# A change to a kernel

A Trainium2 kernel in raw Bass. Each change is traced through the code before it is run; then its result is given, and at the end why.

## The inputs

From the reference program:

~~~python
kernel_name = 'mk_decoder_preln_d2_seqx_r8_4beb38'
~~~

The reference program's inputs, by name, type and shape:

~~~text
x: float32 [4, 256, 256]
ctx_512: float32 [4, 1601, 64]
L0_attn_Wk: float32 [256, 256]
L0_attn_Wv: float32 [256, 256]
L0_attn_Wr: float32 [256, 256]
L0_attn_Wo: float32 [256, 256]
L0_attn_time_decay: float32 [16, 16]
L0_attn_time_first: float32 [16, 16]
L0_xattn_Wq: float32 [2048, 256]
L0_xattn_w_kc_q: float32 [16, 128, 192]
L0_xattn_w_kc_kv: float32 [16, 128, 64]
L0_xattn_W_qr: float32 [16, 192, 64]
L0_xattn_W_kr: float32 [16, 64, 64]
L0_xattn_Wo: float32 [256, 2048]
L0_ffn_gate_weight: float32 [8, 256]
L0_ffn_w1: float32 [8, 256, 256]
L0_ffn_w2: float32 [8, 256, 256]
L1_attn_w_qkv: float32 [3072, 256]
L1_attn_w_o: float32 [256, 2048]
L1_attn_qn_g: float32 [128]
L1_attn_qn_b: float32 [128]
L1_attn_kn_g: float32 [128]
L1_attn_kn_b: float32 [128]
L1_xattn_Wq: float32 [256, 256]
L1_xattn_Wkv_expand: float32 [512, 64]
L1_xattn_Wout: float32 [256, 256]
L1_ffn_router_w: float32 [16, 256]
L1_ffn_router_bias: float32 [16]
L1_ffn_Wu: float32 [16, 256, 128]
L1_ffn_Wg: float32 [16, 256, 128]
L1_ffn_Wd: float32 [16, 128, 256]
L1_ffn_Su: float32 [1, 256, 256]
L1_ffn_Sg: float32 [1, 256, 256]
L1_ffn_Sd: float32 [1, 256, 256]
~~~

## The kernel

This version passes the check below. Parts that the changes do not touch are left out, as marked.

~~~python
from contextlib import ExitStack
import numpy as np
import concourse.bass as bass
from concourse import mybir
P = 128
F32 = mybir.dt.float32
F32R = mybir.dt.float32r
BF16 = mybir.dt.bfloat16
U32 = mybir.dt.uint32
IndirectOffsetOnAxis = bass.IndirectOffsetOnAxis
ALU = mybir.AluOpType
ACT = mybir.ActivationFunctionType
AX = mybir.AxisListType.X
LN_EPS = 1e-5
B, T, C = 4, 256, 256
NT = B * T // P
KC = C // P
# ... lines 18 to 25 left out
E0, E1 = 8, 16
CAP0 = 160
SLOTS0 = E0 * CAP0
# ... lines 29 to 34 left out
class PsumBanks:
# ... lines 36 to 54 left out
    def filled(self, key):
        return self.filled_sem, self.jobs[key][0] + 1
    def emptied(self, key):
        by, n = self.jobs[key][1:3]
        return self.emptied_sem[by], n
    def take(self, key, by):
        self.taken[by] += 1
        assert self.jobs[key][1:3] == (by, self.taken[by]), (key, self.jobs[key], self.taken)
        return self.bank(key)
def decoder(nc, x, ctx_512, L0_attn_Wk, L0_attn_Wv, L0_attn_Wr, L0_attn_Wo, L0_attn_time_decay, L0_attn_time_first,
# ... lines 65 to 69 left out
    with ExitStack() as ctx:
# ... lines 71 to 73 left out
        def sem(name):
            return ctx.enter_context(nc.semaphore(name))
        X = sb("X", [P, NT, C])
# ... lines 77 to 84 left out
        def at(name, offset, shape, dt=F32):
            size = int(np.prod(shape[1:])) * 4
            assert offset + size <= room, (name, offset + size, room)
            return nc.alloc_sbuf_tensor_at(name, shape, dt, offset=arena + offset)
        HN_AT, HT_AT = at("HN", 168192, [P, NT, C]), at("HT", 176384, [P, KC, NT * P])
        HN_3, HT_3 = at("HN_3", 126976, [P, NT, C]), at("HT_3", 135168, [P, KC, NT * P])
        HN, HT = [HN_AT] * 6, [HT_AT] * 6
        HN[2], HT[2] = HN_3, HT_3
# ... lines 93 to 95 left out
        r_w = at("r_w", 0, [P, KC, B * T])
        r_wv = at("r_wv", 8192, [P, KC, B * T])
        r_sig = at("r_sig", 16384, [P, KC, B * T])
        r_num = at("r_num", 24576, [P, KC, B * T])
        r_den = at("r_den", 32768, [P, KC, B * T])
        r_decay = at("r_decay", 40960, [P, KC, B * T])
        r_ones = at("r_ones", 49152, [P, B * T])
# ... lines 103 to 105 left out
        KVR = at("KVR", 91168, [P, B, LT, D])
# ... lines 107 to 129 left out
        QALL = at("QALL", 0, [P, PAIRS, B, 2, T], F32R)
# ... lines 131 to 141 left out
        CTX = at("CTX", 151744, [P, PAIRS, B * T])
        CTXL = at("CTXL", 151744, [P, PAIRS, B * T], F32R)
        UL = at("UL", 184576, [P, PAIRS, C], F32R)
        g_nat = at("g_nat", 34816, [E0, C])
        g_T = at("g_T", 35840, [P, KC, E0])
        f_w1 = at("f_w1", 0, [P, E0, KC, C])
        f_w2 = at("f_w2", 16384, [P, E0, KC, C])
# ... lines 149 to 152 left out
        f_b = at("f_b", 40448, [P, NT, E1])
        f_v = at("f_v", 41472, [P, NT, E1])
        f_oh = at("f_oh", 42496, [P, NT, E1])
        f_oh2 = at("f_oh2", 43520, [P, NT, E1])
# ... lines 157 to 163 stand in the diff
        f_idx = at("f_idx", 46912, [P, NT], U32)
        f_xT = at("f_xT", 47104, [P, KC, SLOTS0])
        f_hT = at("f_hT", 57344, [P, 2, KC * CAP0])
        f_yg = at("f_yg", 159744, [P, NT, C])
        f_xg = at("f_xg", 168192, [P, SLOTS0 // P, C])
# ... lines 169 to 171 left out
        QKT = at("QKT", 0, [P, 20, B * T])
# ... lines 173 to 196 left out
        y_lat = at("y_lat", 159744, [P, B * 2, D])
# ... lines 198 to 202 left out
        y_latT = at("y_latT", 138240, [D, B, T])
        y_hm = at("y_hm", 142336, [P, 2])
        y_kr = at("y_kr", 86016, [P, KC, B * T])
        y_km = [at("y_km0", 94208, [P, 2, B * T]), at("y_km1", 18432, [P, 2, B * T])]
        y_q = at("y_q", 143360, [P, KC, B * T])
        PAD = 32
        y_v = at("y_v", 184576, [P, B, 2, H, PAD])
        y_ax = [at("y_ax0", 176384, [P, 2, B * T]), at("y_ax1", 151552, [P, 2, B * T])]
# ... lines 211 to 230 left out
        e_idx = at("e_idx", 53568, [P, 2 * NT], U32)
        e_qu = at("e_qu", 53632, [P, 2 * NT], U32)
# ... lines 233 to 238 left out
        e_ids = at("e_ids", 54144, [P, 32], U32)
        e_ef = at("e_ef", 54272, [P, 32])
        e_eid = at("e_eid", 54400, [P, 32], U32)
# ... lines 242 to 245 left out
        e_hs = at("e_hs", 102400, [P, 2, B * T])
# ... lines 247 to 254 left out
        xs1 = nc.dram_tensor("token_rows_6", [B * T, C], F32, kind="Internal").ap()
        ys1 = nc.dram_tensor("tile_results_6", [TILES1 * P, C], F32, kind="Internal").ap()
        filled = sem("bank_filled")
        emptied = {"act": sem("bank_emptied_by_act"), "dve": sem("bank_emptied_by_dve"),
                   "act_turned": sem("turned_bank_emptied_by_act"),
                   "dve_shared": sem("shared_bank_emptied_by_dve")}
        banks = PsumBanks(PS, filled, emptied)
# ... lines 262 to 272 left out
        moe0_loaded = sem("moe0_weights_loaded")
# ... lines 274 to 276 left out
        lat_loaded = sem("latent_weights_loaded")
        km_ready = sem("masked_keys_ready")
        v_cleared = sem("padded_values_cleared")
        wo_padded = sem("latent_output_weights_padded")
        moe1_loaded = sem("moe1_weights_loaded")
# ... lines 282 to 290 stand in the diff
        res_back = [sem(f"token_results_loaded_{t}") for t in range(NT)]
        router_loaded = sem("router_loaded")
        xs1_stored = sem("token_rows_stored")
        choice_ready = sem("two_choices_ready")
        onehot_ready = sem("slot_one_hots_ready")
# ... lines 296 to 309 left out
        hn_ready = sem("normalised_tiles")
# ... lines 311 to 365 left out
        UNITS = B * PAIRS
# ... lines 367 to 404 left out
        NEXT0 = [range(GROUP0[e] + 1 if e else 0, GROUP0[min(e + 1, E0 - 1)] + 1) for e in range(E0)]
# ... lines 406 to 417 left out
        def _(pe):
            def begin(key, by):
                ps = banks.claim(key, by)
                if banks.earlier(key) is not None:
                    pe.wait_ge(*banks.emptied(banks.earlier(key)))
                return ps
            def mm(o, a, b, start=True, stop=True, **kw):
                return nc.tensor.matmul(o, a, b, start=start, stop=stop, **kw)
            def turn(key, by, parts):
                ps = begin(key, by)
                c = 0
                for a in parts:
                    r, w = a.shape
                    last = nc.tensor.transpose(ps[0:w, c:c + r], a, ident[0:r, 0:r])
                    c += r
                last.then_inc(filled, 1)
            def turn_x(k, halves=range(2)):
                for g in halves:
                    pe.wait_ge(hn_ready, NT * k + 4 * (g + 1))
# ... lines 437 to 605 left out
            def turned_scores(u, blocks):
# ... lines 607 to 610 left out
                for lt in blocks:
# ... lines 612 to 614 left out
                    mm(ps, KL[b % 2][0:68, lt * P:lt * P + w], QM[u % 2][0:68, :], False, True).then_inc(st_full, 1)
            def context(u, blocks):
# ... lines 617 to 619 left out
                for lt in blocks:
# ... lines 621 to 623 left out
                    for h in range(2):
                        last = mm(CTX_BANK[h * D:(h + 1) * D, 0:T], KVR[0:w, b, lt, :],
                                  PW[c][0:w, j * HALF + h * T:j * HALF + (h + 1) * T], lt == 0, lt == LT - 1)
                    if j == 1 or lt == LT - 1:
                        last.then_inc(ctx_part, 1)
            def weight_sums(u):
                pe.wait_ge(acc_step, ADDS * (u + 1))
                ps = st_begin("sums", u)
                for h in range(2):
                    last = mm(ps[h * D:(h + 1) * D, 0:T], ones[:, 0:D], WS[u % 2][:, h * T:(h + 1) * T])
# ... lines 634 to 666 left out
            def attended(t):
# ... lines 668 to 677 left out
                ps = begin(("xo", t), "dve")
                split_product(ps[:, 0:C], [(context_high(b, p)[:, at_:at_ + P], CTXL[:, p, t * P:(t + 1) * P],
                                            weights_high(p), UL[:, p, :]) for p in range(PAIRS)]).then_inc(filled, 1)
            def turn_half(g):
                pe.wait_ge(hn_ready, NT * 2 + 4 * (g + 1))
                for kc in range(KC):
                    turn(("ht", 2, g, kc), "act" if g or kc else "dve",
                         [HN[2][:, 4 * g + i, kc * P:(kc + 1) * P] for i in range(4)])
            def logits0(g):
                for kc in range(KC):
                    pe.wait_ge(*banks.emptied(("ht", 2, g, kc)))
                ps = begin(("logits0", g), "dve")
                for i in range(4):
                    t = 4 * g + i
                    for kc in range(KC):
                        last = mm(ps[:, i * E0:(i + 1) * E0], HT[2][:, kc, t * P:(t + 1) * P], g_T[:, kc, :], kc == 0, kc == KC - 1)
                last.then_inc(filled, 1)
            def rank0():
                pe.wait_ge(mask_ready, NT - 1)
                ps = begin("rank0", "dve")
# ... lines 698 to 705 stand in the diff
                if e >= 1:
                    pe.wait_ge(*banks.emptied(("xg", GROUP0[e] - 1))) if GROUP0[e] else None
                if e == 0:
                    pe.wait_ge(experts_loaded, 32)
                ps = begin(("u0", e), "act")
                for it in range(KC):
                    for kc in range(KC):
                        last = mm(ps[:, it * CAP0:(it + 1) * CAP0], f_w1[:, e, kc, it * P:(it + 1) * P],
                                  f_xT[:, kc, e * CAP0:(e + 1) * CAP0], kc == 0, kc == KC - 1)
                last.then_inc(filled, 1)
            def down0(e):
                pe.wait_ge(*banks.emptied(("u0", e)))
                ps = begin(("d0", e), "dve")
                for i in range(2):
                    for it in range(KC):
                        o = it * CAP0 + i * CAP0 // 2
                        last = mm(ps[0:CAP0 // 2, i * C:(i + 1) * C], f_hT[:, e % 2, o:o + CAP0 // 2], f_w2[:, e, it, :],
                                  it == 0, it == KC - 1)
                last.then_inc(filled, 1)
            def qkv_weights(kc, groups=range(6)):
                pe.wait_ge(gqa_loaded, 32)
                for g in groups:
                    turn(("awT", kc, g), "act", [a_nat[:, 4 * g + i, kc * P:(kc + 1) * P] for i in range(4)])
            for t in range(2):
                attended(t)
            weight_sums(UNITS - 1)
            for t in range(2, 6):
# ... lines 733 to 739 stand in the diff
            pe.wait_ge(*banks.emptied(("gT", 1)))
            logits0(0)
            qkv_weights(0, range(0, 4))
            turn_half(1)
# ... lines 744 to 750 stand in the diff
                if e < E0:
                    for g in NEXT0[e]:
                        slots_turned(g)
                    up0(e)
# ... lines 755 to 758 left out
            def qkv(n):
                t, g = n // 6, n % 6
                ps = begin(("qkv", t, g), "dve" if g < 5 else "act")
                for kc in range(KC):
                    last = mm(ps, HT[3][:, kc, t * P:(t + 1) * P], a_wT[:, kc, g * HALF:(g + 1) * HALF], kc == 0, kc == 1)
                last.then_inc(filled, 1)
            def qk_turn(n):
                pe.wait_ge(qk_ready, n + 1)
                turn(("qkT", n), "act", [a_m1[:, n % 6, i * P:(i + 1) * P] for i in range(4)])
# ... lines 768 to 775 left out
            def softmax_units(tag, units, turnable, score, use):
                for k in range(len(units) + 4):
                    if k < len(units):
                        score(k, units[k])
                    if 3 <= k < len(units) + 3:
                        m = k - 3
                        pe.wait_ge(*turnable(m))
                        for kb in range(units[m][-1] + 1):
                            turn((tag, "pt", m, kb), "dve" if kb else "act_turned",
# ... lines 785 to 790 left out
            def mask(ps, st, heads):
                diagonal = ps[:, 0:heads * P * (st + 1)].rearrange("p (h k) -> p h k", h=heads)[:, :, st * P:(st + 1) * P]
                mm(diagonal, s_identb[:, :], s_maskb[:, :].unsqueeze(1).to_broadcast([P, heads, P]), True, False,
                   skip_group_check=True)
            def a_score(n, unit):
# ... lines 796 to 798 left out
                for i in range(st + 1):
                    ps = begin(("a", "s", n, i), "act")
                    heads = 4 // (st + 1)
                    mask(ps, st, heads)
                    for j in range(heads):
                        h = 4 * g + i * 2 + j
                        last = mm(ps[:, j * nk:(j + 1) * nk], QKT[:, h, tok], QKT[:, H + g, 2 * b * P:2 * b * P + nk], False,
                                  j == heads - 1, skip_group_check=True)
                    last.then_inc(filled, 1)
            def a_use(n, unit):
                b, g, st = unit
                ps = begin(("a", "o", n), "dve")
                for kb in range(st + 1):
                    last = mm(ps, a_v[:, 2 * b + kb, g * P:(g + 1) * P], s_pt[:, n % 2, kb, :], kb == 0, kb == st)
                last.then_inc(filled, 1)
            def latents():
                pe.wait_ge(lat_loaded, 16 * (4 + B))
                turn("ykvT", "act", [y_wkv[:, i, :] for i in range(4)])
                for g in range(2):
                    turn(("ylat", g), "act", [y_lat[:, 4 * g + i, :] for i in range(4)])
                turn("ywqT", "act", [y_wq[:, ot, kc * P:(kc + 1) * P] for kc in range(KC) for ot in range(KC)])
                for ct in range(KC):
                    for g in range(2):
                        pe.wait_ge(*banks.emptied(("ylat", g)))
                        ps = begin(("yk", ct, g), "act")
                        mm(ps, y_kvT[:, ct * P:(ct + 1) * P], y_latT[:, 2 * g:2 * g + 2, :]).then_inc(filled, 1)
                for b in range(B):
# ... lines 826 to 895 left out
            def rank1():
# ... lines 897 to 900 left out
                mm(ps[:, P:2 * P], ones[:, :], both).then_inc(filled, 1)
# ... lines 902 to 921 left out
            def tile_down(j):
                pe.wait_ge(*banks.emptied(("eh", j)))
                ps = begin(("ey", j), "act")
                mm(ps[:, 0:C], e_hT[:, j % 2, :], m_wd[:, bass.ds(of_tile[j], 1), :]).then_inc(filled, 1)
# ... lines 926 to 958 left out
        def _(act):
            steps = [0]
            def link(ins):
                steps[0] += 1
                ins.then_inc(act_step, 1)
                act.wait_ge(act_step, steps[0])
            def copy_out(key, dst, src=None):
                ps = banks.take(key, "act")
                act.wait_ge(*banks.filled(key))
                nc.scalar.activation(dst, src(ps) if src else ps, ACT.Copy).then_inc(emptied["act"], 1)
# ... lines 969 to 1076 left out
            def context_out(u):
                b, p = divmod(u, PAIRS)
                act.wait_ge(ctx_part, CHUNKS * (u + 1))
                nc.scalar.activation(CTX[:, p, b * T:(b + 1) * T], CTX_BANK[:, 0:T], ACT.Copy).then_inc(ctx_read, 1)
            def high_part(u):
                b, p = divmod(u, PAIRS)
                act.wait_ge(norm_done, u + 1)
                nc.scalar.activation(context_high(b, p), CTX[:, p, b * T:(b + 1) * T], ACT.Copy).then_inc(ch_ready, 1)
# ... lines 1085 to 1100 left out
            copy_out(("gT", 0), g_T[:, 0, :], lambda ps: ps[:, 0:E0])
            copy_out(("gT", 1), g_T[:, 1, :], lambda ps: ps[:, 0:E0])
            deviations(2, 1)
            for g in range(4):
                copy_out(("awT", 0, g), a_wT[:, 0, g * HALF:(g + 1) * HALF])
            for kc in range(KC):
                heads_out(2, 1, kc)
            for g in range(4, 6):
                copy_out(("awT", 0, g), a_wT[:, 0, g * HALF:(g + 1) * HALF])
            act.wait_ge(e_shift, 1)
            nc.scalar.activation(f_e[:, :, 0:E0], f_b[:, :, 0:E0], ACT.Exp).then_inc(e_exp, 1)
            for g in range(6):
                copy_out(("awT", 1, g), a_wT[:, 1, g * HALF:(g + 1) * HALF])
            for g in range(8):
# ... lines 1115 to 1122 stand in the diff
                    act.wait_ge(*banks.filled(("d0", e - 2)))
                nc.scalar.activation(f_hT[:, e % 2, :], ps[:, 0:KC * CAP0], ACT.Gelu).then_inc(emptied["act"], 1)
            for g in range(2):
                deviations(3, g)
            ht_out(3)
            ended(act, 3)
            def qk_out(n):
                t, g = n // 5, n % 5
                copy_out(("qkT", n), QKT[:, 4 * g:4 * g + 4, t * P:(t + 1) * P])
# ... lines 1132 to 1138 left out
            for n in range(5 * NT + 4):
# ... lines 1140 to 1151 left out
                if n % 5 == 0 and n >= 5 and n <= 5 * NT:
                    copy_out(("qkv", n // 5 - 1, 5), a_v[:, n // 5 - 1, :])
# ... lines 1154 to 1156 left out
            def softmax_units(tag, units, base_n, scale):
                for k in range(len(units) + 3):
                    if k >= 3:
# ... lines 1160 to 1163 left out
                        ps = banks.take(key, "act_turned")
                        act.wait_ge(*banks.filled(key))
                        nc.scalar.activation(s_pt[:, m % 2, 0, :], ps, ACT.Copy).then_inc(emptied["act_turned"], 1)
                    if k < len(units):
# ... lines 1168 to 1173 left out
                        for i in range(4 // per):
                            ps = banks.take((tag, "s", k, i), "act")
# ... lines 1176 to 1183 left out
            copy_out("ykvT", y_kvT[:, :], lambda ps: ps[0:D, :])
            for g in range(2):
                copy_out(("ylat", g), y_latT[:, 2 * g:2 * g + 2, :], lambda ps: ps[0:D, :])
            copy_out("ywqT", y_wqT[:, :, :])
            for ct in range(KC):
                for g in range(2):
                    copy_out(("yk", ct, g), y_kr[:, ct, g * HALF:(g + 1) * HALF])
            act.wait_ge(v_cleared, 1)
            for b in range(B):
                copy_out(("yv", b), y_v[:, b, :, :, 0:16], lambda ps: ps.rearrange("p (k h d) -> p k h d", k=2, h=H))
# ... lines 1194 to 1235 left out
        def _(dve):
            steps = [0]
            def link(ins):
                steps[0] += 1
                ins.then_inc(dve_step, 1)
                dve.wait_ge(dve_step, steps[0])
            V = nc.vector
            def copy_out(key, dst, src=None):
                ps = banks.take(key, "dve")
                dve.wait_ge(*banks.filled(key))
                V.tensor_copy(dst, src(ps) if src else ps).then_inc(emptied["dve"], 1)
            def normalise(k, g, before=None):
# ... lines 1248 to 1260 left out
                for t in tiles:
                    V.tensor_scalar(HN[k][:, t, :], X[:, t, :], mv[:, t, 0:1], rstd[:, t:t + 1],
                                    ALU.subtract, ALU.mult).then_inc(hn_ready, 1)
# ... lines 1264 to 1266 left out
            def added(tag):
                def add(t):
# ... lines 1269 to 1275 left out
            def residual(key, t):
                ps = banks.take(key, "dve")
                dve.wait_ge(*banks.filled(key))
                V.tensor_tensor(X[:, t, :], X[:, t, :], ps[:, 0:C], ALU.add).then_inc(emptied["dve"], 1)
# ... lines 1280 to 1289 left out
            for ct in range(KC):
# ... lines 1291 to 1300 left out
                V.tensor_tensor_scan(r_num[:, ct, :], r_decay[:, ct, :], r_wv[:, ct, :], 0.0, ALU.mult, ALU.add).then_inc(scan_step, 1)
                V.tensor_tensor_scan(r_den[:, ct, :], r_decay[:, ct, :], r_w[:, ct, :], 0.0, ALU.mult, ALU.add).then_inc(scan_step, 1)
# ... lines 1303 to 1309 left out
            for g in range(2):
                for kc in range(KC):
# ... lines 1312 to 1314 left out
                    V.tensor_tensor(z_HTl[:, g, kc, :], ps, z_HTh[:, g, kc, :].bitcast(F32), ALU.subtract).then_inc(emptied["dve"], 1)
# ... lines 1316 to 1340 left out
            for n in range(2 * PAIRS):
                if n + 1 < 2 * PAIRS:
                    rotate(n + 1)
                if n == 2 * PAIRS - 2:
                    for q in range(4):
# ... lines 1346 to 1349 left out
                        V.tensor_tensor(KL[0][0:D, cols], ps[0:D, 0:w], KH[0][0:D, cols].bitcast(F32),
                                        ALU.subtract).then_inc(emptied["dve"], 1)
                if n < 2 * PAIRS - 1:
                    lows(n)
            def keys(b, q):
# ... lines 1355 to 1357 left out
                V.tensor_tensor(KL[b % 2][0:D, cols], st_bank("keys", b, q)[0:D, 0:w], KH[b % 2][0:D, cols].bitcast(F32),
                                ALU.subtract).then_inc(kl_ready, 1)
            def maxima(n):
# ... lines 1361 to 1365 left out
                V.tensor_reduce(pm[u % 2][:, :, i // 3, i % 3], src, AX, ALU.max).then_inc(nat_read, 1)
            def tail_maxima(u):
# ... lines 1368 to 1371 left out
                V.tensor_reduce(pm[u % 2][:, :, :, 3], src, AX, ALU.max).then_inc(tail_read, 1)
            def all_maxima(u):
# ... lines 1374 to 1377 left out
                V.tensor_reduce(nm[u % 2][:, :].rearrange("p (h s) -> p h s", h=2), pm[u % 2][:, :, :, :], AX, ALU.max,
                                negate=True).then_inc(mx_ready, 1)
            def maximum_rows(u):
# ... lines 1381 to 1383 left out
                V.tensor_tensor(QM[u % 2][64:68, :].rearrange("p (j t) -> p j t", j=4),
                                st_bank("maxima", u)[0:4, 0:P].unsqueeze(1).to_broadcast([4, 4, P]),
                                ident[0:4, 0:4].unsqueeze(2).to_broadcast([4, 4, P]), ALU.mult).then_inc(qm_ready, 1)
            def normalised(u):
                b, p = divmod(u, PAIRS)
                dve.wait_ge(sum_full, u + 1)
                sums = st_bank("sums", u)[:, 0:T]
# ... lines 1391 to 1393 left out
                out_ = CTX[:, p, b * T:(b + 1) * T]
                V.tensor_tensor(out_, out_, sums, ALU.mult).then_inc(norm_done, 1)
            def low_part(u):
                b, p = divmod(u, PAIRS)
                dve.wait_ge(ch_ready, u + 1)
                V.tensor_tensor(CTXL[:, p, b * T:(b + 1) * T], CTX[:, p, b * T:(b + 1) * T], context_high(b, p).bitcast(F32),
                                ALU.subtract).then_inc(cl_ready, 1)
            def weights_low_part(p):
                dve.wait_ge(uh_ready, p + 1)
                V.tensor_tensor(UL[:, p, :], U[:, p, :], weights_high(p).bitcast(F32), ALU.subtract).then_inc(ul_ready, 1)
# ... lines 1404 to 1435 left out
            def attended(t):
# ... lines 1437 to 1439 left out
                if t == 6:
                    copy_out(("ht", 2, 0, 0), HT[2][:, 0, 0:HALF])
# ... lines 1442 to 1444 left out
            def bcast(a, n):
                return a.unsqueeze(2).to_broadcast([P, a.shape[1], n])
            def first_choice(tiles, E, src, dst, m):
                v = f_v[:, tiles, 0:E]
                link(V.tensor_reduce(f_mx[:, m, tiles], src[:, tiles, 0:E], AX, ALU.max))
                link(V.tensor_tensor(v, src[:, tiles, 0:E], bcast(f_mx[:, m, tiles], E), ALU.is_equal))
# ... lines 1451 to 1457 stand in the diff
                copy_out(("logits0", g), f_l[:, tiles, 0:E0], lambda ps: ps[:, 0:4 * E0].rearrange("p (t e) -> p t e", t=4))
                dve.wait_ge(*banks.emptied(("logits0", g)))
                first_choice(tiles, E0, f_l, f_oh, 0)
                for t in range(1, 5) if g == 0 else range(5, NT):
                    dve.wait_ge(mask_ready, t - 1) if t > 1 else None
                    V.tensor_tensor(f_pre[:, t, 0:E0], f_pre[:, t - 1, 0:E0], f_oh[:, t - 1, 0:E0], ALU.add).then_inc(mask_ready, 1)
            V.tensor_tensor(f_b[:, :, 0:E0], f_l[:, :, 0:E0], bcast(f_mx[:, 0, :], E0), ALU.subtract).then_inc(e_shift, 1)
            ps = banks.take("rank0", "dve")
            rank = ps[:, 0:NT * E0].rearrange("p (t e) -> p t e", t=NT)
            dve.wait_ge(*banks.filled("rank0"))
            link(V.tensor_scalar(f_v[:, :, 0:E0], rank, float(CAP0), float(1 << 16), ALU.is_ge, ALU.mult))
            dve.wait_ge(slots_cleared, 1)
            V.tensor_tensor(f_v[:, :, 0:E0], f_v[:, :, 0:E0], rank, ALU.add).then_inc(emptied["dve"], 1)
            dve.wait_ge(*banks.emptied("rank0"))
            link(V.tensor_tensor(f_v[:, :, 0:E0], f_v[:, :, 0:E0], f_base[:, :].unsqueeze(1).to_broadcast([P, NT, E0]), ALU.add))
# ... lines 1473 to 1478 stand in the diff
            def weigh(key, n, e):
                ps = banks.take(key, "dve")
                dve.wait_ge(*banks.filled(key))
                if n >= 2:
                    dve.wait_ge(*banks.emptied((key[0], n - 2, key[2])))
                for tt in range(2):
                    t = 4 * (n % 2) + 2 * key[2] + tt
                    ins = V.scalar_tensor_tensor(X[:, t, :], ps[:, tt * C:(tt + 1) * C], f_comb[:, t, e:e + 1], X[:, t, :],
                                                 ALU.mult, ALU.add)
                ins.then_inc(emptied["dve"], 1)
            def centre(kc):
                for g in range(5):
                    dve.wait_ge(*banks.emptied(("awT", kc, g)))
                for h in (0, 10):
                    qk = a_wT[:, kc, h * P:(h + 10) * P].rearrange("p (h d) -> p h d", d=P)
                    mu = a_mu[:, kc, h:h + 10]
                    link(V.tensor_reduce(mu, qk, AX, ALU.add))
                    link(V.tensor_scalar(mu, mu, 1.0 / P, None, ALU.mult))
                    link(V.tensor_tensor(qk, qk, mu.unsqueeze(2).to_broadcast([P, 10, P]), ALU.subtract))
                    yield
            def result(t):
                dve.wait_ge(res_back[t], 16)
                V.scalar_tensor_tensor(X[:, t, :], f_yg[:, t, :], f_mx[:, 2, t:t + 1], X[:, t, :],
                                       ALU.mult, ALU.add).then_inc(res_added, 1)
                dve.wait_ge(res_added, t + 1)
            for kc in range(KC):
# ... lines 1505 to 1513 stand in the diff
                    if e >= 4:
                        dve.wait_ge(res_sent[(e - 1) % 3], 16 * ((e - 1) // 3))
                    V.tensor_copy(f_y[:, (e - 1) % 3, :], ps[0:CAP0 // 2, :]).then_inc(emptied["dve"], 1)
            normalise(3, 0, result)
# ... lines 1518 to 1520 left out
            def table(a):
                return a.unsqueeze(1).to_broadcast([P, 4, a.shape[1]])
            def m1_of(n):
                return a_m1[:, n % 6, :].rearrange("p (h d) -> p h d", h=4)
            def parts(n):
                i, s = n % 5 // 4, n // 5 % 2
                key = ("qkv", n // 5, n % 5)
                ps = banks.take(key, "dve")
# ... lines 1529 to 1538 left out
                V.tensor_reduce(a_ss[:, n % 4, :], a_sq[:, n % 2, :].rearrange("p (h d) -> p h d", h=4), AX,
                                ALU.add).then_inc(emptied["dve"], 1)
# ... lines 1541 to 1551 left out
            def softmax_units(tag, units, base_n, scale, after):
                for k in range(len(units) + 4):
                    if k < len(units):
                        per, nk = heads_in_bank(tag, units[k]), P * (units[k][-1] + 1)
                        for i in range(4 // per):
                            key = (tag, "s", k, i)
                            dve.wait_ge(*banks.filled(key))
                            ins = V.tensor_reduce(s_mx[:, k % 3, i * per:(i + 1) * per],
                                                  banks.bank(key)[:, 0:per * nk].rearrange("p (h k) -> p h k", h=per), AX, ALU.max)
# ... lines 1561 to 1566 left out
                    if 3 <= k < len(units) + 3 and units[k - 3][-1]:
# ... lines 1568 to 1570 left out
                        copy_out((tag, "pt", m, 1), s_pt[:, m % 2, 1, :])
                    if k >= 4:
                        after(k - 4, units[k - 4])
            def a_after(n, unit):
                b, g, st = unit
                copy_out(("a", "o", n), QKT[:, 4 * g:4 * g + 4, (2 * b + st) * P:(2 * b + st + 1) * P])
# ... lines 1577 to 1579 left out
            def y_after(n, unit):
                b, ct, hg, st = unit
                copy_out(("y", "o", n), y_ax[ct][:, hg, (2 * b + st) * P:(2 * b + st + 1) * P], lambda ps: ps[:, 0:P])
# ... lines 1583 to 1585 left out
            copy_out(("ht", 5, 1, 0), HT[5][:, 0, HALF:2 * HALF])
# ... lines 1587 to 1603 left out
            V.tensor_tensor(e_any[:, :, :].rearrange("p e t -> p t e"), e_oh[:, 0, :, :], e_oh[:, 1, :, :], ALU.add).then_inc(choice_ready, 1)
# ... lines 1605 to 1607 left out
            for half in range(2):
                V.tensor_tensor(half_of(f_e, half), logits[half], bcast(half_of(f_mx[:, 0, :], half), E1),
                                ALU.subtract).then_inc(emptied["dve_shared"], 1)
# ... lines 1611 to 1615 left out
            V.tensor_tensor(flat(e_rank), flat(e_incl), ps[:, 0:P], ALU.add).then_inc(emptied["dve"], 1)
# ... lines 1617 to 1634 left out
            for k in range(2):
                V.tensor_tensor(e_B[:, NT * k:NT * (k + 1), :], bcast(e_q[:, NT * k:NT * (k + 1)], P),
                                e_iota.unsqueeze(1).to_broadcast([P, NT, P]), ALU.is_equal).then_inc(onehot_ready, 1)
# ... lines 1638 to 1643 left out
            V.tensor_reduce(e_idf[:, :], ps[:, 0:64].rearrange("p (s j) -> p j s", s=2), AX, ALU.add).then_inc(emptied["dve"], 1)
# ... lines 1645 to 1673 left out
            for t in range(NT):
                dve.wait_ge(*banks.emptied(("sd", t)))
                dve.wait_ge(both_back[t], 32)
                V.scalar_tensor_tensor(X[:, t, :], e_yg[:, t, 0, :], e_w[:, 0, t:t + 1], X[:, t, :], ALU.mult, ALU.add).then_inc(both_added, 1)
                dve.wait_ge(both_added, t + 1)
                V.scalar_tensor_tensor(X[:, t, :], e_yg[:, t, 1, :], e_w[:, 1, t:t + 1], X[:, t, :], ALU.mult, ALU.add).then_inc(x_final, 1)
            ended(dve, 6)
        @block.gpsimd
        def _(pool):
            G = nc.gpsimd
            steps = [0]
            def link(ins):
                steps[0] += 1
                ins.then_inc(pool_step, 1)
                pool.wait_ge(pool_step, steps[0])
# ... lines 1689 to 1705 left out
            def split(p):
# ... lines 1707 to 1712 left out
                for i in range(2):
                    ins = G.tensor_tensor(low[i], parts[i], high[i].bitcast(F32), ALU.subtract)
# ... lines 1715 to 1718 left out
            def roped(b):
# ... lines 1720 to 1723 left out
                link(G.tensor_tensor(r, kt1[:, :, :], kt2[:, :, :], ALU.add))
# ... lines 1725 to 1727 left out
            pool.wait_ge(kv_loaded, 16 * (2 * B + 2))
# ... lines 1729 to 1745 left out
            def added_up(u):
                for i in range(5):
# ... lines 1748 to 1752 left out
                    G.tensor_tensor(ACC[:, :], PW[0][:, :] if i == 0 else ACC[:, :], PW[i + 1][:, :], ALU.add).then_inc(acc_step, 1)
# ... lines 1754 to 1756 left out
                G.tensor_tensor(WS[u % 2][:, :], ACC[:, 0:HALF], ACC[:, HALF:2 * HALF], ALU.add).then_inc(acc_step, 1)
                pool.wait_ge(acc_step, ADDS * u + 6)
                pool.wait_ge(p_ready, LT * (u + 1))
                G.tensor_tensor(WS[u % 2][0:LREST, :], WS[u % 2][0:LREST, :], PW[6][0:LREST, :], ALU.add).then_inc(acc_step, 1)
            for u in range(UNITS):
                b, p = divmod(u, PAIRS)
                n = (u + 1) // PAIRS + 1 if u else 1
                if (u == 0 or p == PAIRS - 1) and n < B:
# ... lines 1765 to 1769 left out
            def head_tables(i, s):
# ... lines 1771 to 1775 left out
                link(G.tensor_tensor(a_bt[:, i, s, :], a_cos[:, s, :], bias, ALU.mult))
                link(G.tensor_tensor(a_tmp[:, s, 0:64], a_sin[:, s, 0:64], bias[:, 64:128], ALU.mult))
                link(G.tensor_tensor(a_tmp[:, s, 64:128], a_sin[:, s, 64:128], bias[:, 0:64], ALU.mult))
                link(G.tensor_tensor(a_bt[:, i, s, :], a_bt[:, i, s, :], a_tmp[:, s, :], ALU.add))
# ... lines 1780 to 1794 stand in the diff
                pool.wait_ge(res_sent[i], 16 * len(range(i, E0, 3)))
            for t in range(NT):
                G.indirect_dma_start(f_yg[:, t, :], None, ys0, IndirectOffsetOnAxis(ap=f_idx[:, t:t + 1], axis=0),
                                     bounds_check=last_slot, oob_is_err=False).then_inc(res_back[t], 16)
            ended(pool, 3)
            def rotated(n):
                pool.wait_ge(m_part, n + 1)
                G.tensor_tensor(a_m1[:, n % 6, :], a_m1[:, n % 6, :], a_m2[:, n % 2, :], ALU.add).then_inc(m_sum, 1)
            def biased(n):
# ... lines 1804 to 1806 left out
                G.tensor_tensor(m1, m1, a_bt[:, i, s, :].unsqueeze(1).to_broadcast([P, 4, P]), ALU.add).then_inc(qk_ready, 1)
# ... lines 1808 to 1829 left out
            pool.wait_ge(lat_loaded, 16 * (4 + B))
# ... lines 1831 to 1840 left out
            for j in range(TILES1):
                if j >= 8:
                    pool.wait_ge(*banks.filled(("ex", j - 8)))
                G.indirect_dma_start(e_x[:, j % 8, :], None, xs1, IndirectOffsetOnAxis(ap=e_ids[:, j:j + 1], axis=0)).then_inc(tile_back[j % 8], 16)
            for i in range(4):
                pool.wait_ge(tile_sent[i], 16 * len(range(i, TILES1, 4)))
            for t in range(NT):
                for k in range(2):
                    G.indirect_dma_start(e_yg[:, t, k, :], None, ys1, IndirectOffsetOnAxis(ap=e_idx[:, k * NT + t:k * NT + t + 1], axis=0)).then_inc(both_back[t], 16)
            ended(pool, 6)
        @block.sync
        def _(sp):
# ... lines 1853 to 1881 left out
            for b in range(B):
# ... lines 1883 to 1895 left out
            for u in range(UNITS):
# ... lines 1897 to 1899 left out
                for h in range(2):
                    sp.dma_start(QM[u % 2][0:D, h * T:(h + 1) * T].bitcast(F32),
                                 QALL[h * D:(h + 1) * D, p, b, h, :].bitcast(F32)).then_inc(qh_moved[u % 2], 16)
            sp.wait_ge(phase_ended, 4 * 2)
# ... lines 1904 to 1924 stand in the diff
                             f_y[:, e % 3, :].rearrange("p (i c) -> p i c", i=2)).then_inc(res_sent[e % 3], 16)
            sp.wait_ge(phase_ended, 4 * 3)
            sp.dma_start(s_mask[:, :], mask_c).then_inc(masks_loaded, 16)
            sp.wait_ge(*banks.filled(("a", "o", len(A_UNITS) - 1)))
# ... lines 1929 to 1931 left out
            for b in range(B):
                sp.dma_start(y_lat[:, 2 * b:2 * b + 2, :], ctx_512[b, 0:T, :].rearrange("(t p) d -> p t d", p=P)).then_inc(lat_loaded, 16)
# ... lines 1934 to 1946 left out
            sp.dma_start(e_c[:, 0:473], tri_c[:, P:P + 473]).then_inc(moe1_loaded, 16)
# ... lines 1948 to 1954 left out
            for g in range(2):
                sp.wait_ge(hn_ready, NT * 5 + 4 * (g + 1))
                sp.dma_start(xs1[4 * g * P:4 * (g + 1) * P, :].rearrange("(t p) c -> p t c", p=P),
                             HN[5][:, 4 * g:4 * (g + 1), :]).then_inc(xs1_stored, 16)
# ... lines 1959 to 1965 left out
def shape_constants():
# ... lines 1967 to 1971 left out
    a = np.repeat(angles(T, QW, 10000.0), 2, axis=-1)
    cos, sin = np.cos(a), np.sin(a)
    half = QW // 2
    other = np.concatenate([sin[:, half:], -sin[:, :half]], axis=-1)
    pair = lambda t: np.tile(np.concatenate([t.T[i] for i in (slice(0, P), slice(0, P), slice(P, QW), slice(P, QW))])
                             .reshape(3, P, T).transpose(1, 0, 2), (1, 1, 2))
    c["cosq_c"], c["sinq_c"] = pair(cos), pair(other)
    a = np.zeros((LT * P, D), f)
    a[:L] = np.repeat(angles(L, D, 10000.0), 2, axis=-1)
# ... lines 1981 to 1987 left out
    c["tri_c"] = np.concatenate([
        tri, row(np.arange(P)), row(P * np.arange(32)), row(np.arange(32)), np.arange(P, dtype=f)[:, None],
        row(P * np.tile(np.arange(NT), 2)), row(P * np.arange(8)), row(np.tile(np.arange(NT) > 0, E1)), tri - 1], axis=1)
    a = angles(T, P, 1000000.0)
# ... lines 1992 to 2024 left out
~~~

## The check

Each version is built for the chip and then run in the instruction-level simulator with its race detector on. The run must end, and the outputs must be finite and agree with the reference within bounds. A version can fail by a data race, a semaphore race, a deadlock, NaN or inf, wrong values, a read of memory that it has not written, or a refusal by the build. The simulator fills memory that was never written with NaN and refuses most reads of bytes that still belong to an earlier tile.

## Change 1, to the kernel above

~~~diff
--- before.py
+++ after.py
@@ -157,7 +157,18 @@
         f_pre = at("f_pre", 44544, [P, NT, E1])
         f_mx = at("f_mx", 45568, [P, 4, NT])
         f_comb = at("f_comb", 45824, [P, NT, E1X])
-        xs0 = nc.dram_tensor("slot_rows_3", [SLOTS0, C], F32, kind="Internal").ap()
+        xs0 = nc.dram_tensor("token_rows_3", [B * T, C], F32, kind="Internal").ap()
+        TILES0 = SLOTS0 // P
+        f_c = at("f_c", 32768, [P, 256])
+        f_iota, f_tiles, f_p, f_high = f_c[:, 0:P], f_c[:, 128:128 + TILES0], f_c[:, 192:193], f_c[:, 193:193 + NT]
+        f_B = at("f_B", 190720, [P, NT, P], BF16)
+        f_A = at("f_A", 57344, [P, NT, 2, TILES0], BF16)
+        f_one = at("f_one", 58368, [P, NT, TILES0], BF16)
+        f_qu = at("f_qu", 59392, [P, NT], U32)
+        f_q = at("f_q", 59424, [P, NT])
+        f_jq = at("f_jq", 59456, [P, NT])
+        f_idf = at("f_idf", 33856, [P, TILES0])
+        f_ids = at("f_ids", 33792, [P, TILES0], U32)
         ys0 = nc.dram_tensor("slot_results_3", [SLOTS0, C], F32, kind="Internal").ap()
         f_base = at("f_base", 46848, [P, E0])
         f_slot = at("f_slot", 46880, [P, NT])
@@ -282,9 +293,10 @@
         x_high1 = sem("normalised_high_parts_2")
         w1_split = sem("folded_query_weights_split")
         slots_cleared = sem("slot_rows_cleared")
-        slots_zeroed = sem("slot_rows_zeroed")
         slots_ready = sem("token_slots_ready")
-        rows_sent = sem("token_rows_sent")
+        slot_onehot = sem("first_slot_one_hots_ready")
+        slot_ids = sem("slot_tokens_ready")
+        rows_sent = sem("token_rows_stored_3")
         res_added = sem("token_results_added")
         rows_back = [sem(f"slot_rows_loaded_{g}") for g in range(SLOTS0 // P // 2)]
         res_sent = [sem(f"slot_results_sent_{i}") for i in range(3)]
@@ -698,8 +710,8 @@
                 mm(ps[:, 0:NT * E0], f_tri[:, :], f_oh[:, :, 0:E0], True, False)
                 mm(ps[:, 0:NT * E0], ones[:, :], f_pre[:, :, 0:E0], False, True).then_inc(filled, 1)
             def slots_turned(g):
-                pe.wait_ge(rows_back[g], 16)
-                turn(("xg", g), "dve" if g % 2 else "act",
+                pe.wait_ge(rows_back[g], 32)
+                turn(("xg", g), "act",
                      [f_xg[:, j, kc * P:(kc + 1) * P] for kc in range(KC) for j in (2 * g, 2 * g + 1)])
             def up0(e):
                 pe.wait_ge(*banks.emptied(("xg", GROUP0[e])))
@@ -733,7 +745,7 @@
                 attended(t)
             turn_half(0)
             attended(6)
-            pe.wait_ge(moe0_loaded, 16 * 3)
+            pe.wait_ge(moe0_loaded, 16 * 4)
             turn(("gT", 0), "act", [g_nat[:, 0:P]])
             turn(("gT", 1), "act", [g_nat[:, P:C]])
             attended(7)
@@ -744,7 +756,13 @@
             logits0(1)
             qkv_weights(0, range(4, 6))
             rank0()
-            qkv_weights(1)
+            qkv_weights(1, range(0, 4))
+            pe.wait_ge(slot_onehot, 1)
+            ps = begin("ids0", "dve")
+            for t in range(NT):
+                last = mm(ps[:, 0:2 * TILES0], f_B[:, t, :], f_A[:, t, :, :].rearrange("p s j -> p (s j)"), t == 0, t == NT - 1)
+            last.then_inc(filled, 1)
+            qkv_weights(1, range(4, 6))
             for g in range(8):
                 turn(("awo", g), "act", [a_wo[:, ot, h * P:(h + 1) * P] for h in (2 * g, 2 * g + 1) for ot in range(KC)])
             for e in range(E0 + 1):
@@ -1115,8 +1133,7 @@
                 copy_out(("awo", g), a_woT[:, 2 * g:2 * g + 2, :])
             for e in range(E0):
                 for g in NEXT0[e]:
-                    if g % 2 == 0:
-                        copy_out(("xg", g), f_xT[:, :, 2 * g * P:2 * (g + 1) * P], lambda ps: ps.rearrange("p (k s) -> p k s", k=KC))
+                    copy_out(("xg", g), f_xT[:, :, 2 * g * P:2 * (g + 1) * P], lambda ps: ps.rearrange("p (k s) -> p k s", k=KC))
                 ps = banks.take(("u0", e), "act")
                 act.wait_ge(*banks.filled(("u0", e)))
                 if e >= 2:
@@ -1451,7 +1468,7 @@
                 link(V.tensor_tensor(v, v, f_rev[:, tiles, 0:E], ALU.mult))
                 link(V.tensor_reduce(f_mx[:, 3, tiles], v, AX, ALU.max))
                 link(V.tensor_tensor(dst[:, tiles, 0:E], v, bcast(f_mx[:, 3, tiles], E), ALU.is_equal))
-            dve.wait_ge(moe0_loaded, 16 * 3)
+            dve.wait_ge(moe0_loaded, 16 * 4)
             link(V.memset(f_pre[:, 0, :], 0.0))
             for g in range(2):
                 tiles = slice(4 * g, 4 * g + 4)
@@ -1473,6 +1490,20 @@
             link(V.tensor_tensor(f_v[:, :, 0:E0], f_v[:, :, 0:E0], f_oh[:, :, 0:E0], ALU.mult))
             link(V.tensor_reduce(f_slot[:, :], f_v[:, :, 0:E0], AX, ALU.add))
             V.tensor_copy(f_idx[:, :], f_slot[:, :]).then_inc(slots_ready, 1)
+            dve.wait_ge(slots_ready, 1)
+            link(V.tensor_scalar(f_qu[:, :], f_idx[:, :], P - 1, None, ALU.bitwise_and))
+            link(V.tensor_copy(f_q[:, :], f_qu[:, :]))
+            link(V.tensor_tensor(f_jq[:, :], f_slot[:, :], f_q[:, :], ALU.subtract))
+            link(V.tensor_tensor(f_one[:, :, :], bcast(f_jq[:, :], TILES0), f_tiles.unsqueeze(1).to_broadcast([P, NT, TILES0]), ALU.is_equal))
+            V.tensor_scalar(f_A[:, :, 0, :], f_one[:, :, :], f_p, None, ALU.mult)
+            V.tensor_tensor(f_A[:, :, 1, :], f_one[:, :, :], bcast(f_high, TILES0), ALU.mult)
+            V.tensor_tensor(f_B[:, :, :], bcast(f_q[:, :], P), f_iota.unsqueeze(1).to_broadcast([P, NT, P]),
+                            ALU.is_equal).then_inc(slot_onehot, 1)
+            ps = banks.take("ids0", "dve")
+            dve.wait_ge(*banks.filled("ids0"))
+            V.tensor_reduce(f_idf[:, :], ps[:, 0:2 * TILES0].rearrange("p (s j) -> p j s", s=2), AX, ALU.add).then_inc(emptied["dve"], 1)
+            dve.wait_ge(*banks.emptied("ids0"))
+            V.tensor_copy(f_ids[:, :], f_idf[:, :]).then_inc(slot_ids, 1)
             dve.wait_ge(e_exp, 1)
             link(V.tensor_reduce(f_mx[:, 1, :], f_e[:, :, 0:E0], AX, ALU.add))
             link(V.reciprocal(f_mx[:, 2, :], f_mx[:, 1, :]))
@@ -1505,9 +1536,6 @@
                 for _ in centre(kc):
                     pass
             for e in range(E0 + 1):
-                for g in NEXT0[e] if e < E0 else ():
-                    if g % 2:
-                        copy_out(("xg", g), f_xT[:, :, 2 * g * P:2 * (g + 1) * P], lambda ps: ps.rearrange("p (k s) -> p k s", k=KC))
                 if e >= 1:
                     ps = banks.take(("d0", e - 1), "dve")
                     dve.wait_ge(*banks.filled(("d0", e - 1)))
@@ -1780,15 +1808,13 @@
                 pool.drain().then_inc(tables_ready, 1)
             for e in range(E0):
                 G.memset(f_base[:, e:e + 1], float(e * CAP0))
-            G.memset(f_xg[:, :, :], 0.0)
             pool.drain().then_inc(slots_cleared, 1)
             link(G.memset(f_yg[:, :, :], 0.0))
             last_slot = G.to_reg(SLOTS0 - 1)
-            pool.wait_ge(slots_zeroed, 16)
-            pool.wait_ge(slots_ready, 1)
-            for t in range(NT):
-                G.indirect_dma_start(xs0, IndirectOffsetOnAxis(ap=f_idx[:, t:t + 1], axis=0), HN[2][:, t, :], None,
-                                     bounds_check=last_slot, oob_is_err=False).then_inc(rows_sent, 16)
+            pool.wait_ge(rows_sent, 32)
+            pool.wait_ge(slot_ids, 1)
+            for j in range(TILES0):
+                G.indirect_dma_start(f_xg[:, j, :], None, xs0, IndirectOffsetOnAxis(ap=f_ids[:, j:j + 1], axis=0)).then_inc(rows_back[j // 2], 16)
             for n in range(4):
                 head_tables(n // 2, n % 2)
             for i in range(3):
@@ -1904,21 +1930,22 @@
             sp.dma_start(g_nat[:, :], L0_ffn_gate_weight).then_inc(moe0_loaded, 16)
             sp.dma_start(f_rev[:, :, :], rev_c).then_inc(moe0_loaded, 16)
             sp.dma_start(f_tri[:, :], tri_c[:, 0:P]).then_inc(moe0_loaded, 16)
+            sp.dma_start(f_c[:, 0:209], tri_c[:, P:P + 209]).then_inc(moe0_loaded, 16)
             sp.dma_start(a_nat[:, :, :], L1_attn_w_qkv.rearrange("(o p) c -> p o c", p=P)).then_inc(gqa_loaded, 16)
             sp.dma_start(a_wo[:, :, :], L1_attn_w_o.rearrange("(o p) k -> p o k", p=P)).then_inc(gqa_loaded, 16)
+            def rows_stored(g):
+                sp.wait_ge(hn_ready, NT * 2 + 4 * (g + 1))
+                sp.dma_start(xs0[4 * g * P:4 * (g + 1) * P, :].rearrange("(t p) c -> p t c", p=P),
+                             HN[2][:, 4 * g:4 * (g + 1), :]).then_inc(rows_sent, 16)
+            rows_stored(0)
             sp.wait_ge(*banks.emptied(("xo", NT - 1)))
+            rows_stored(1)
             sp.dma_start(a_cos[:, :, :], cos1_c).then_inc(gqa_bcast, 16)
             sp.dma_start(a_sin[:, :, :], sin1_c).then_inc(gqa_bcast, 16)
             for i, a in enumerate((L1_attn_qn_g, L1_attn_qn_b, L1_attn_kn_g, L1_attn_kn_b)):
                 sp.dma_start(a_gb[:, i, :], a.partition_broadcast(P)).then_inc(gqa_bcast, 16)
-            sp.wait_ge(slots_cleared, 1)
-            sp.dma_start(xs0.rearrange("(j p) c -> p j c", p=P), f_xg[:, :, :]).then_inc(slots_zeroed, 16)
             sp.dma_start(f_w1[:, :, :, :], L0_ffn_w1.rearrange("e (k p) i -> p e k i", p=P)).then_inc(experts_loaded, 16)
             sp.dma_start(f_w2[:, :, :, :], L0_ffn_w2.rearrange("e (k p) i -> p e k i", p=P)).then_inc(experts_loaded, 16)
-            sp.wait_ge(rows_sent, 16 * NT)
-            for g in range(SLOTS0 // P // 2):
-                sp.dma_start(f_xg[:, 2 * g:2 * g + 2, :],
-                             xs0[2 * g * P:2 * (g + 1) * P, :].rearrange("(j p) c -> p j c", p=P)).then_inc(rows_back[g], 16)
             for e in range(E0):
                 sp.wait_ge(*banks.emptied(("d0", e)))
                 sp.dma_start(ys0[e * CAP0:(e + 1) * CAP0, :].rearrange("(i p) c -> p i c", i=2),
~~~

### Trace

**Step 1, the hunks.**
- Allocations: xs0 becomes [B*T, C]; TILES0 = 1280/128 = 10; new f_c, f_B, f_A, f_one, f_qu, f_q, f_jq, f_idf, f_ids.
- Semaphores: slots_zeroed goes; slot_onehot and slot_ids are added; rows_sent keeps its name.
- PE: slots_turned waits for 32 and always names "act"; moe0_loaded waits for 64; a new job "ids0" sits between two parts of qkv_weights(1).
- ACT: copies every xg group.
- DVE: moe0_loaded 64; slot decoding, the ids0 reduction, f_ids; its xg copies go.
- Pool: the f_xg memset and the scatter go; ten gathers into f_xg enter.
- SP: loads f_c, stores HN[2] in two halves, drops the zero store and the reloads.

**Step 2, bytes.** f_w1 takes 8·2·256·4 = 16384, so f_w2 ends at 32768. f_c runs 32768–33792, f_ids 33792–33832, f_idf 33856–33896, and g_nat starts at 34816. f_xT is 47104 + 10240 = 57344, so f_A (57344–57664), f_one (58368–58688) and f_qu, f_q, f_jq (59392–59488) all lie inside f_hT (57344–59904). f_B starts at 190720. UL is 8 pairs · 1024 bytes from 184576 and ends at 192768, so f_B shares its last bytes. `at` counts 4 bytes an element: 190720 + 4096 = 194816. y_v is 4·2·16·32·4 = 16384 from 184576, reaching 200960, and already meets the same assertion. Space is available. Tenants of lines 131–141 and 169–171 are not printed.

**Step 3, does f_hT destroy f_A or f_q early?** ACT writes f_hT[:, 0] after `act.wait_ge(*banks.filled(("u0", e)))`. PE issues u0(0) after the ids0 matmuls, and the skill's TensorE page says matmuls start and complete in program order. PE began ids0 only after slot_onehot, raised by the f_B instruction, the last DVE reader of f_q; f_one and f_jq were read before it. Every reader is finished when Gelu starts.

**Step 4, the constants.** tri_c after column P holds arange(P) at 0–127, P·arange(32) at 128–159, arange(32) at 160–191, the partition number at 192, and P·tile(arange(8), 2) at 193–208: 209 columns, the slice that is loaded. f_tiles = columns 128–137 = 0, 128, ..., 1152. f_p = column 192, f_high = 193–200 = 0..896. These agree. DVE waits for `moe0_loaded, 16 * 4`, four DMAs in all, so the total admits no partial mixture.

**Step 5, slot arithmetic.** A token at slot 300: f_qu = 300 & 127 = 44, f_jq = 256, f_one marks j = 2. f_A[:, t, 0, 2] = p and f_A[:, t, 1, 2] = 128t; both are exact in bf16 (p ≤ 127; 128t has a one to three bit mantissa). The matmul contracts over token partitions: out[q, (s j)] sums over eight t. With unique slots one token contributes, so the reduction over s gives 128t + p. Slot 1279 gives q = 127, j = 9. A dropped token has slot ≥ 65536, f_jq beyond 1152, no mark. Empty slots get id 0, a valid row. All 128·10 entries of f_ids are written.

**Step 6, DVE hazards.** f_idx is awaited through slots_ready before the bitwise step; f_qu, f_q, f_jq and f_one are each linked. The two f_A writes touch disjoint halves and have no increment of their own. Does slot_onehot cover them? The skill describes VectorE as strict FIFO with a drain between ops, and the increment sits on the later f_B write; the PE is the reader, so no same-engine read follows. f_idf is awaited through emptied before f_ids is copied. Operand forms are legal: one PSUM input in the reduction, fp32 output, a [P, 1] fp32 pointer scalar.

**Step 7, bank bookkeeping.** take asserts each reader's order. PE claims for dve: logits0(1), rank0, ids0, d0(0).... DVE takes rank0, ids0, then d0. For act: awT(1,0..3), awT(1,4..5), awo 0–7, then for each e the xg groups of NEXT0[e] and u0(e). ACT takes exactly that series now that parity is gone. up0's waits use emptied(("xg", g)), which resolves the owner through jobs. Matching.

**Step 8, can it wait in a circle?** PE stops at slot_onehot; DVE needs rank0 filled (already issued) and slots_cleared. Pool raises slots_cleared before any new wait. ACT at this point drains awT(1,0..3) after e_shift, which DVE raises before taking rank0. Then DVE stops at ids0 filled; PE needs only the bank's earlier job emptied. Pool waits for rows_sent 32 and slot_ids, and PE's slots_turned(0) waits for the gathers. SP's rows_stored(0) needs hn_ready 20, which PE's turn_half(0) needs before attended(6) as well, so it precedes xo(7). rows_stored(1) needs 24, from normalise(2, 1), which depends on none of SP's later loads. ACT's Gelu(e) waits for d0(e−2), which PE would have issued by then as long as lines 755–758 still place down0 one trip behind. No cycle shows.

**Step 9, the gathers.** HN[2] tile t, partition p goes to xs0 row 128t + p, the same numbering as f_ids. Both stores add 16, so 32 means both landed. The skill's DMA page makes the full count the only proof of arrival, and warns of two DMAs sharing a semaphore. rows_back[g] gets tiles 2g and 2g+1 and PE waits for 32, the sum of both, so no partial mix passes. f_xg is 168192–178432 and lies inside CTX, which runs to 184512; slot_ids follows ids0 on PE, behind attended(7), so CTXL readers are done.

**Step 10, waits that went with removed blocks.** Pool no longer waits for slots_ready, yet it uses f_idx later; slot_ids is a later DVE increment and closes that. SP no longer waits for slots_cleared before the expert loads into 0–32768; xo(7) emptied still stands there, after all attention products. f_yg's memset lost its neighbour but no wait, and what gates it against CTX lies in unprinted lines; the printed text alters only how soon it starts after the drain. f_ids is read by gathers whose completion PE awaits.

**Step 11, f_B's early tenant.** A reader of 190720–192768 belonging to attention (for example a part of U or its low part UL) would have finished before rank0 filled, since PE issues attended(7) first. A live GQA table there is not shown.

**Step 12, weighing.** No step leads to a failure. The riskiest access is the gather into f_xg by f_ids, closed by `pool.wait_ge(rows_sent, 32)` and `pool.wait_ge(slot_ids, 1)`; after it the unseen tenancy of f_B. The forecast is a pass.

Verdict before the run: it passes the check (chance of passing: 85 in 100).

### Result

The version passed the check. It also gave the right result on a Trainium2 chip.

## Why change 1 passed

A near version read memory that it had not written, or went out of bounds:

~~~text
RuntimeError: Attempt to read data for sbuf tensor f_ids_149 (id: 113) accessed memory that's potentially conflicting with
  - f_hT_154 (line 88, 
~~~

From that version to this one:

~~~diff
--- before.py
+++ after.py
@@ -160,5 +160,5 @@
         xs0 = nc.dram_tensor("token_rows_3", [B * T, C], F32, kind="Internal").ap()
         TILES0 = SLOTS0 // P
-        f_c = at("f_c", 32768, [P, 512])
+        f_c = at("f_c", 32768, [P, 256])
         f_iota, f_tiles, f_p, f_high = f_c[:, 0:P], f_c[:, 128:128 + TILES0], f_c[:, 192:193], f_c[:, 193:193 + NT]
         f_B = at("f_B", 190720, [P, NT, P], BF16)
@@ -168,6 +168,6 @@
         f_q = at("f_q", 59424, [P, NT])
         f_jq = at("f_jq", 59456, [P, NT])
-        f_idf = at("f_idf", 59488, [P, TILES0])
-        f_ids = at("f_ids", 59552, [P, TILES0], U32)
+        f_idf = at("f_idf", 33856, [P, TILES0])
+        f_ids = at("f_ids", 33792, [P, TILES0], U32)
         ys0 = nc.dram_tensor("slot_results_3", [SLOTS0, C], F32, kind="Internal").ap()
         f_base = at("f_base", 46848, [P, E0])
~~~

The easiest place to break was the address of f_ids, which the ten gathers on the Pool queue read until the last one. This version holds it at `f_ids = at("f_ids", 33792, [P, TILES0], U32)`: 33792 to 33832, after f_c, now 256 columns ending at 33792, and before f_idf at 33856 and g_nat at 34816. f_hT spans 57344 to 59904.

The near version put f_ids at 59552 to 59592, inside f_hT's second half (58624 to 59904), which Gelu fills for odd e. `pe.wait_ge(rows_back[g], 32)` covers only tiles 2g and 2g+1, so experts can start while later gathers still need f_ids; nothing makes ACT wait for all ten. The message names exactly this pair, a read of f_ids against f_hT. That the writer was Gelu of e = 1 beside a later gather is likely; the message does not name the instructions.

The other tables left inside f_hT are safe: PE issues u0(0) after the ids0 matmuls, and `slot_onehot` follows the last readers of f_q, f_jq and f_one. The rule comes from the code's addresses and the message. This version also gave the right result on a chip; the near version's chip behaviour is not run.

The trace in hindsight. The forecast was right. Step 2 decided it by placing f_ids at 33792–33832 and the reused tables inside f_hT; step 3 then closed those tables by PE order. One figure in step 2 is false: f_one holds 80 BF16 elements and ends at 58528, not 58688, which counts four bytes an element where f_A's range counts two. The verdict does not rest on it.

Step 3 asked only about the tables left inside f_hT, and step 12 named the gather's two waits as the riskiest access; the long life of f_ids against Gelu, the hazard of the near version, was never stated. Step 2 also left f_c's overlap with QALL unexamined.

Steps 2, 8, 10 and 11 leaned on left-out lines: unprinted tenants, down0's place in the loop, f_yg's gate, and f_B's earlier tenant. The pass settles these for the simulated run.

To carry over. When a change puts new tables into an arena range that a later buffer reuses, follow each table to its last reader. An index table read by a series of gathers must stay clear of buffers written as soon as the first gathered groups arrive.
